# First-image load path: token rows land in their own ring chunks, double-buffered DVE rows, and a software-pipelined reorder and copy-in on the scalar engine

A Trainium2 kernel in raw Bass, reviewed for correctness before it was run.

## The reference

~~~python
import numpy as np
import jax
import jax.numpy as jnp
def _softmax(x, axis=-1):
    return jax.nn.softmax(x, axis=axis)
def _gelu(x):
    return jax.nn.gelu(x, approximate=True)
def _silu(x):
    return jax.nn.silu(x)
def _sigmoid(x):
    return jax.nn.sigmoid(x)
def _layernorm(x, axis=-1, eps=1e-5):
    m = jnp.mean(x, axis=axis, keepdims=True)
    v = jnp.var(x, axis=axis, keepdims=True)
    return (x - m) / jnp.sqrt(v + eps)
def _scatter_add(tgt, idx, src, axis=0):
    return tgt.at[idx].add(src)
def _segment_sum(src, seg, n):
    return jax.ops.segment_sum(src, seg, n)
kernel_name = 'mk_conv_preact_d2_conv_nhwc512_5986df'
def setup_inputs(seed: int = 0):
    np.random.seed(seed)
    _w = jnp.asarray
    def _rec_inputs():
        import jax
        import jax.numpy as jnp
        _gk = jax.random.key(seed)
        x = -0.000125 + 0.9999 * jax.random.normal(jax.random.fold_in(_gk, 1), (8, 64, 128, 512), jnp.float32)
        return x
    x = _rec_inputs()
    def _L0_conv_setup():
        import jax, jax.numpy as jnp
        import numpy as np
        B, T1, T2, D, O = (8, 64, 128, 512, 512)
        key = jax.random.key(seed)
        k1, k2, k3 = jax.random.split(key, 3)
        X = jax.random.normal(k1, (B, T1, T2, D), dtype=jnp.float32)
        W = jax.random.normal(k2, (D, O), dtype=jnp.float32) * (1.0 / np.sqrt(D))
        b = jax.random.normal(k3, (O,), dtype=jnp.float32) * 0.01
        return {'X': X, 'W': W, 'b': b}
    _L0_conv_all = _L0_conv_setup()
    _L0_conv_in = {k: v for k, v in _L0_conv_all.items() if k in ('W', 'b', )}
    del _L0_conv_all
    def _L1_conv_setup():
        import jax, jax.numpy as jnp
        import numpy as np
        B, T1, T2, D, O = (8, 64, 128, 512, 512)
        key = jax.random.key(seed)
        k1, k2, k3 = jax.random.split(key, 3)
        X = jax.random.normal(k1, (B, T1, T2, D), dtype=jnp.float32)
        W = jax.random.normal(k2, (D, O), dtype=jnp.float32) * (1.0 / np.sqrt(D))
        b = jax.random.normal(k3, (O,), dtype=jnp.float32) * 0.01
        return {'X': X, 'W': W, 'b': b}
    _L1_conv_all = _L1_conv_setup()
    _L1_conv_in = {k: v for k, v in _L1_conv_all.items() if k in ('W', 'b', )}
    del _L1_conv_all
    return {
        "x": x,
        "L0_conv_W": _L0_conv_in["W"],
        "L0_conv_b": _L0_conv_in["b"],
        "L1_conv_W": _L1_conv_in["W"],
        "L1_conv_b": _L1_conv_in["b"],
    }
def reference(x, L0_conv_W, L0_conv_b, L1_conv_W, L1_conv_b):
    import jax
    import jax.numpy as jnp
    def _L0_conv_ref(X, W, b):
        import jax, jax.numpy as jnp
        import numpy as np
        B, T1, T2, D, O = (8, 64, 128, 512, 512)
        return jnp.tanh(jnp.einsum('btsd,do->btso', X, W) + b)
    def _L1_conv_ref(X, W, b):
        import jax, jax.numpy as jnp
        import numpy as np
        B, T1, T2, D, O = (8, 64, 128, 512, 512)
        return jnp.tanh(jnp.einsum('btsd,do->btso', X, W) + b)
    def _gn(v, G=32, eps=1e-5):
        B_, H_, W_, C_ = v.shape
        g = v.reshape(B_, H_, W_, G, C_ // G)
        m = jnp.mean(g, axis=(1, 2, 4), keepdims=True)
        s = jnp.var(g, axis=(1, 2, 4), keepdims=True)
        return ((g - m) / jnp.sqrt(s + eps)).reshape(v.shape)
    def _ln_c(v, eps=1e-6):
        m = jnp.mean(v, axis=-1, keepdims=True)
        s = jnp.var(v, axis=-1, keepdims=True)
        return (v - m) / jnp.sqrt(s + eps)
    def _ln_t(v, eps=1e-5):
        m = jnp.mean(v, axis=-1, keepdims=True)
        s = jnp.var(v, axis=-1, keepdims=True)
        return (v - m) / jnp.sqrt(s + eps)
    def _to_tokens(v):
        B_, H_, W_, C_ = v.shape
        return v.reshape(B_, H_ * W_, C_)
    def _from_tokens(t, like):
        return t.reshape(like.shape)
    x = x + _L0_conv_ref(_gn(x), L0_conv_W, L0_conv_b)
    x = x + _L1_conv_ref(_gn(x), L1_conv_W, L1_conv_b)
    return x
_drawn_inputs = setup_inputs
def setup_inputs(seed=0):
    import zlib
    import numpy as np
    out = dict(_drawn_inputs(seed))
    spreads = {}
    factors = {'L0_conv_b': 8.0, 'L1_conv_b': 8.0}
    for name, (base, spread) in spreads.items():
        noise = np.random.default_rng([zlib.crc32(name.encode()), seed]).standard_normal(out[name].shape)
        drawn = base * np.exp(spread * noise) if base else spread * noise
        out[name] = jnp.asarray(drawn.astype(out[name].dtype))
    for name, factor in factors.items():
        out[name] = (out[name] * factor).astype(out[name].dtype)
    return out
~~~

## The kernel before

This version passed the check below.

~~~python
from contextlib import ExitStack
import concourse.bass as bass
from concourse import mybir
F32 = mybir.dt.float32
F32R = mybir.dt.float32r
ALU = mybir.AluOpType
ACT = mybir.ActivationFunctionType
P = 128
IMAGES, HEIGHT, WIDTH, CHANNELS = 8, 64, 128, 512
GROUPS = 32
PER_GROUP = CHANNELS // GROUPS
EPS = 1e-5
LAYERS = 2
TOKENS = HEIGHT * WIDTH
KT = CHANNELS // P
CHUNK = 512
CHUNKS = TOKENS // CHUNK
UNITS = LAYERS * CHUNKS
LAST = CHUNKS - 1
STEPS = KT * KT
Q = 32
QUADS = P // Q
BLOCKS = CHUNK // Q
AT_EARLY = 4
AT_L1 = (8, 13, 17, 22)
AT_IN = (8, 13, 17, 22)
THREES = CHUNKS // 3
FIRST_TURNED = KT * (THREES + 1)
BN = 6
EARLY = CHUNKS - 2
BASE = 1
def preact_conv_stack(nc, x, w0, b0, w1, b1, out):
    def quads(a):
        return a.rearrange("n h w c -> n (h w) c").rearrange("n (j b i) (q d) -> n j q i b d", b=BLOCKS, i=Q, q=QUADS)
    x_quads, out_quads = quads(x), quads(out)
    x_tokens = x[0].rearrange("h w c -> (h w) c").rearrange("(j g p) c -> j p g c", g=KT, p=P)
    with ExitStack() as ctx:
        def sb(name, shape, dt=F32):
            return ctx.enter_context(nc.sbuf_tensor(name, shape, dt))
        def psum(name, shape):
            return ctx.enter_context(nc.psum_tensor(name, shape, F32))
        def sem(name):
            return ctx.enter_context(nc.semaphore(name))
        ring = sb("ring", [P, CHUNKS, KT, CHUNK])
        w_hi = sb("w_hi", [P, LAYERS, KT, CHANNELS], F32R)
        w_lo = sb("w_lo", [P, LAYERS, KT, CHANNELS], F32R)
        x_hi = sb("x_hi", [P, KT, CHUNK], F32R)
        x_lo = sb("x_lo", [P, KT, CHUNK], F32R)
        xn = sb("xn", [P, 2, CHUNK])
        th = sb("th", [P, KT, CHUNK])
        rows_in = sb("rows_in", [P, 2, BLOCKS, KT, Q])
        rows_out = sb("rows_out", [P, 2, BLOCKS, KT, Q])
        bias = sb("bias", [P, LAYERS, KT])
        group_mean = sb("group_mean", [P, P])
        stats = sb("stats", [P, KT, (CHUNKS + 1) * BN])
        early_agg = sb("early_agg", [P, KT, 2])
        minus_early = sb("minus_early", [P, KT])
        agg = sb("agg", [P, KT, 2])
        channel_var = sb("channel_var", [P, KT])
        moments = sb("moments", [P, KT, 2])
        minus_drift = sb("minus_drift", [P, KT])
        minus_mean = sb("minus_mean", [P, KT])
        var_eps = sb("var_eps", [P, KT])
        power = sb("power", [P, 1])
        rstd = sb("rstd", [P, KT])
        shift = sb("shift", [P, KT])
        scratch = rows_out[:, 0].rearrange("p b k i -> p (b k i)").rearrange("p (k c) -> p k c", k=KT)
        token_rows = [a.rearrange("p b k i -> p (b k i)").rearrange("p (g c) -> p g c", g=KT)
                      for a in (rows_in[:, 1], rows_out[:, 1])]
        tile_rows = [ring[:, LAST - 2], ring[:, LAST - 1]]
        identity = xn[:, 0, 0:P]
        w_raw = [th[:, :, :], scratch]
        acc = [[psum(f"acc{h}{o}", [P, CHUNK]) for o in range(KT)] for h in range(2)]
        early_sums = acc[0][KT - 1]
        moment_sums = acc[1][0]
        filled = sem("filled")
        identity_ready = sem("identity_ready")
        consts = sem("consts")
        w_come = [sem(f"w_come{l}") for l in range(LAYERS)]
        bias_come = sem("bias_come")
        w_high = sem("w_high")
        w_split = sem("w_split")
        rows_come = [sem(f"rows_come{i}") for i in range(2)]
        stored = [sem(f"stored{i}") for i in range(2)]
        first_come = [sem(f"first_come{i}") for i in range(3)]
        reordered = sem("reordered")
        transposed = sem("transposed")
        copied_in = sem("copied_in")
        turned_in = sem("turned_in")
        staged = sem("staged")
        turned_out = sem("turned_out")
        xn_ready = sem("xn_ready")
        hi_ready = sem("hi_ready")
        lo_ready = sem("lo_ready")
        steps_done = sem("steps_done")
        tanh_done = sem("tanh_done")
        added = sem("added")
        agg_ready = sem("agg_ready")
        parts_ready = sem("parts_ready")
        moments_ready = sem("moments_ready")
        moments_done = sem("moments_done")
        drift_kept = sem("drift_kept")
        var_ready = sem("var_ready")
        mean_ready = sem("mean_ready")
        early_ready = sem("early_ready")
        early_done = sem("early_done")
        early_kept = sem("early_kept")
        rstd_ready = sem("rstd_ready")
        shift_ready = sem("shift_ready")
        def used(u, k, by_output):
            return STEPS * u + ((KT - 1) * KT + k + 1 if by_output else KT * (k + 1))
        def summed(u, o, by_output):
            return STEPS * u + (KT * (o + 1) if by_output else (KT - 1) * KT + o + 1)
        def tanhs(u, o):
            return KT * (u + 1) + o + 1
        def loads(n, c):
            return CHUNKS // 2 * (n - 1) + c // 2 + 1 + (n if c % 2 == 0 else 0)
        def turns(n, c, k):
            return FIRST_TURNED + KT * (CHUNKS * (n - 1) + c) + k + 1
        def copies(m, k):
            return KT * (m + 2) + k + 1
        def w_parts(l, q):
            raw = w_raw[l].rearrange("p k (q o i) -> p q k o i", q=QUADS, i=Q)[:, q]
            hi, lo = (w[:, l].rearrange("p k (o q i) -> p q k o i", q=QUADS, i=Q)[:, q] for w in (w_hi, w_lo))
            return raw, hi, lo
        block = ctx.enter_context(nc.Block())
        @block.sync
        def _(sp):
            def load_half(n, c, half):
                for q in range(QUADS):
                    sp.dma_start(rows_in[Q * q:Q * q + Q, half].rearrange("i b k d -> i b (k d)"),
                                 x_quads[n, c, q]).then_inc(rows_come[half], 16)
            def load(n, c, half):
                sp.wait_ge(turned_in, turns(n, c - 2, KT - 1))
                load_half(n, c, half)
            def load_for_dve(j, first=False):
                if not first:
                    sp.wait_ge(turned_in, KT * j)
                for q in range(QUADS):
                    sp.dma_start(rows_in[Q * q:Q * q + Q, 0].rearrange("i b k d -> i b (k d)"),
                                 x_quads[0, 3 * j, q]).then_inc(first_come[2], 16)
            def load_for_pe(j, i, first=False):
                if not first:
                    sp.wait_ge(reordered, KT * (2 * j + i - 1))
                sp.dma_start(token_rows[i], x_tokens[3 * j + 1 + i]).then_inc(first_come[i], 16)
            def load_three(j, first=False):
                load_for_dve(j, first)
                load_for_pe(j, 0, first)
                load_for_pe(j, 1, first)
            def load_w(l, w, b):
                w_quads = w.rearrange("(q k i) o -> q i k o", q=QUADS, i=Q)
                b_quads = b.rearrange("(q k i) -> q i k", q=QUADS, i=Q)
                for q in range(QUADS):
                    sp.dma_start(w_raw[l][Q * q:Q * q + Q], w_quads[q]).then_inc(w_come[l], 16)
                    with nc.allow_non_contiguous_dma(reason="one bias value per partition"):
                        sp.dma_start(bias[Q * q:Q * q + Q, l, :], b_quads[q]).then_inc(bias_come, 16)
            def store(n, c, half):
                sp.wait_ge(turned_out, BASE + KT * (CHUNKS * n + c + 1))
                for q in range(QUADS):
                    sp.dma_start(out_quads[n, c, q], rows_out[Q * q:Q * q + Q, half]
                                 .rearrange("i b k d -> i b (k d)")).then_inc(stored[half], 16)
            def load_last_early(n, first=False):
                sp.wait_ge(turned_in, FIRST_TURNED if first else turns(n - 1, LAST - 1, KT - 1))
                load_half(n, LAST, 0)
            def exchange(n, more=True):
                sp.wait_ge(staged, KT * (n + 1))
                load_half(n + 1, 0, 0)
                load(n + 1, 1, 1)
                with sp.Fori(0, CHUNKS // 2 - 1) as pair:
                    for h in range(2):
                        store(n, 2 * pair + h, h)
                        load(n + 1, 2 * pair + h + 2, h)
                store(n, LAST - 1, 0)
                if more:
                    load_last_early(n + 2)
                store(n, LAST, 1)
            for h in range(2):
                sp.sem_inc(stored[h], BASE)
            load_three(0, first=True)
            load_w(0, w0, b0)
            load_w(1, w1, b1)
            with sp.Fori(1, THREES) as j:
                load_three(j)
            load_for_dve(THREES)
            load_last_early(1, first=True)
            with sp.Fori(0, IMAGES - 2) as n:
                exchange(n)
            exchange(IMAGES - 2, False)
            with sp.Fori(0, CHUNKS // 2) as pair:
                for h in range(2):
                    store(IMAGES - 1, 2 * pair + h, h)
            for h in range(2):
                sp.wait_ge(stored[h], BASE + 16 * QUADS * IMAGES * CHUNKS // 2)
        @block.gpsimd
        def _(pool):
            pool.memset(identity, 1.0).then_inc(filled, 1)
            pool.memset(group_mean[:, :], 1.0 / PER_GROUP).then_inc(filled, 1)
            pool.memset(power[:, :], -0.5).then_inc(consts, 1)
            pool.wait_ge(filled, 1)
            pool.affine_select(out=identity, in_=identity, compare_op=ALU.is_equal, fill=0.0, base=0,
                               pattern=[[-1, P]], channel_multiplier=1).then_inc(identity_ready, 1)
            pool.wait_ge(filled, 2)
            blocks = group_mean[:, :].rearrange("p (g i) -> p g i", i=PER_GROUP)
            pool.affine_select(out=blocks, in_=blocks, compare_op=ALU.is_ge, fill=0.0, base=0,
                               pattern=[[-PER_GROUP, P // PER_GROUP], [0, PER_GROUP]],
                               channel_multiplier=1).then_inc(filled, 1)
            pool.wait_ge(filled, 3)
            pool.affine_select(out=blocks, in_=blocks, compare_op=ALU.is_ge, fill=0.0, base=PER_GROUP - 1,
                               pattern=[[PER_GROUP, P // PER_GROUP], [0, PER_GROUP]],
                               channel_multiplier=-1).then_inc(consts, 1)
            pool.wait_ge(consts, 1)
            for l in range(LAYERS):
                for q in range(QUADS):
                    raw, hi, lo = w_parts(l, q)
                    pool.wait_ge(w_high, QUADS * l + q + 1)
                    pool.tensor_tensor(lo, raw, hi.bitcast(F32), ALU.subtract).then_inc(w_split, 1)
            def scale_and_shift(stage, k):
                pool.wait_ge(var_ready, KT * stage + k + 1)
                pool.tensor_tensor(rstd[:, k:k + 1], var_eps[:, k:k + 1], power[:, :], ALU.pow)\
                    .then_inc(rstd_ready, 1)
                pool.wait_ge(rstd_ready, KT * stage + k + 1)
                pool.wait_ge(mean_ready, KT * stage + k + 1)
                pool.tensor_tensor(shift[:, k:k + 1], minus_mean[:, k:k + 1], rstd[:, k:k + 1], ALU.mult)\
                    .then_inc(shift_ready, 1)
            def add(u, chunk, o):
                pool.wait_ge(tanh_done, tanhs(u, o))
                pool.tensor_tensor(th[:, o], ring[:, chunk, o], th[:, o], ALU.add).then_inc(added, 1)
            def image(n, more):
                for k in range(KT):
                    scale_and_shift(LAYERS * n + 1, k)
                u = UNITS * n + CHUNKS
                with pool.Fori(0, LAST) as c:
                    for o in range(KT):
                        add(u + c, c, o)
                for o in range(KT):
                    if more and o == KT - 1:
                        scale_and_shift(LAYERS * (n + 1), o)
                    add(u + LAST, LAST, o)
                    if more and o < KT - 1:
                        scale_and_shift(LAYERS * (n + 1), o)
            for k in range(KT):
                scale_and_shift(0, k)
            with pool.Fori(0, IMAGES - 1) as n:
                image(n, True)
            image(IMAGES - 1, False)
        @block.tensor
        def _(pe):
            def step(u, layer, by_output, h, s, first=False):
                o, k = divmod(s, KT) if by_output else (s % KT, s // KT)
                bank = acc[h][o][:, :]
                if o == 0:
                    pe.wait_ge(lo_ready, KT * u + k + 1)
                if k == 0 and not first:
                    pe.wait_ge(tanh_done, tanhs(u - 2, o))
                cols = slice(o * P, (o + 1) * P)
                pe.matmul(bank, w_lo[:, layer, k, cols], x_hi[:, k], start=(k == 0), stop=False)
                pe.matmul(bank, w_hi[:, layer, k, cols], x_lo[:, k], start=False, stop=False)
                pe.matmul(bank, w_hi[:, layer, k, cols], x_hi[:, k], start=False,
                          stop=(k == KT - 1)).then_inc(steps_done, 1)
            def early_means(stage, last=None):
                pe.wait_ge(early_ready, KT * stage + KT)
                if last is not None:
                    pe.wait_ge(tanh_done, tanhs(last - 1, KT - 1))
                pe.matmul(early_sums[:, 0:KT], group_mean[:, :], early_agg[:, :, 0], start=True, stop=True)\
                    .then_inc(early_done, 1)
            def group_moments(stage, k, last=None):
                pe.wait_ge(moments_ready, KT * stage + k + 1)
                if k:
                    pe.wait_ge(var_ready, KT * stage + k)
                elif last is not None:
                    pe.wait_ge(tanh_done, tanhs(last, 0))
                pe.matmul(moment_sums[:, 2 * k:2 * k + 2], group_mean[:, :], moments[:, k], start=True, stop=True)\
                    .then_inc(moments_done, 1)
            def unit(u, layer, by_output, h, between, first=False):
                for s in range(STEPS):
                    step(u, layer, by_output, h, s, first)
                    for what, *args in between.get(s, ()):
                        what(*args)
            def middle(n, layer):
                with pe.Fori(0, CHUNKS // 2 - 1) as pair:
                    for i in range(2):
                        j = 2 * pair + i + 1
                        unit(UNITS * n + CHUNKS * layer + j, layer, False, 1 - i, {})
            def layer0_first(n, first=False):
                stage = LAYERS * n
                if first:
                    between = {2: [(group_moments, 0, 2)], 6: [(group_moments, 0, 3)]}
                else:
                    between = {AT_IN[2] - STEPS: [(group_moments, stage, 2)], AT_IN[3] - STEPS: [(group_moments, stage, 3)]}
                unit(UNITS * n, 0, False, 0, between, first)
            def layer0_rest(n):
                middle(n, 0)
                stage = LAYERS * n + 1
                u = UNITS * n + LAST
                unit(u, 0, True, 1,
                     {AT_EARLY: [(early_means, stage, u)], AT_L1[0]: [(group_moments, stage, 0, u)],
                      AT_L1[1]: [(group_moments, stage, 1)]})
            def layer1(n, incoming):
                stage = LAYERS * n + 1
                unit(UNITS * n + CHUNKS, 1, False, 0,
                     {AT_L1[2] - STEPS: [(group_moments, stage, 2)], AT_L1[3] - STEPS: [(group_moments, stage, 3)]})
                middle(n, 1)
                u = UNITS * n + CHUNKS + LAST
                between = {}
                if incoming:
                    stage = LAYERS * (n + 1)
                    between = {AT_EARLY: [(early_means, stage, u)], AT_IN[0]: [(group_moments, stage, 0, u)],
                               AT_IN[1]: [(group_moments, stage, 1)]}
                unit(u, 1, True, 1, between)
            def transpose_chunk(m, i):
                pe.wait_ge(reordered, KT * (m + 1))
                for k in range(KT):
                    pe.wait_ge(copied_in, copies(m - 2, k))
                    for g in range(KT):
                        done = pe.transpose(acc[i][k][:, P * g:P * g + P], tile_rows[i][:, g, P * k:P * k + P],
                                            identity)
                    done.then_inc(transposed, 1)
            pe.wait_ge(identity_ready, 1)
            with pe.Fori(0, THREES) as j:
                for i in range(2):
                    transpose_chunk(2 * j + i, i)
            pe.wait_ge(copied_in, copies(2 * THREES - 1, KT - 1))
            pe.wait_ge(consts, 2)
            early_means(0)
            group_moments(0, 0)
            group_moments(0, 1)
            pe.wait_ge(w_split, LAYERS * QUADS)
            layer0_first(0, first=True)
            with pe.Fori(0, IMAGES - 1) as n:
                layer0_rest(n)
                layer1(n, True)
                layer0_first(n + 1)
            layer0_rest(IMAGES - 1)
            layer1(IMAGES - 1, False)
        @block.scalar
        def _(act):
            def normalize(u, chunk, k, first=False):
                if not first:
                    act.wait_ge(lo_ready, KT * u + k - 1)
                act.activation(xn[:, k % 2], ring[:, chunk, k], ACT.Identity, bias=shift[:, k:k + 1],
                               scale=rstd[:, k:k + 1]).then_inc(xn_ready, 1)
            def normalize_first(u, stage, k, first=False):
                act.wait_ge(shift_ready, KT * stage + k + 1)
                normalize(u, 0, k, first)
            def high(u, k, by_output, first=False):
                act.wait_ge(xn_ready, KT * u + k + 1)
                if not first:
                    act.wait_ge(steps_done, used(u - 1, k, by_output))
                act.activation(x_hi[:, k], xn[:, k % 2], ACT.Copy).then_inc(hi_ready, 1)
            def squash(u, n, layer, chunk, h, o, by_output, behind):
                act.wait_ge(steps_done, summed(u, o, by_output))
                if behind == 0:
                    act.wait_ge(added, KT * (u - 1) + o + 1)
                elif behind == 1:
                    act.wait_ge(turned_out, BASE + KT * (CHUNKS * n + chunk - 1) + o + 1)
                act.activation(th[:, o], acc[h][o][:, :], ACT.Tanh, bias=bias[:, layer, o:o + 1])\
                    .then_inc(tanh_done, 1)
            def prepare(u, chunk):
                normalize(u, chunk, 0)
                normalize(u, chunk, 1)
                high(u, 0, False)
                high(u, 1, False)
                normalize(u, chunk, 2)
                high(u, 2, False)
            def squash_all(u, n, layer, chunk, next_chunk, h, behind):
                for o in range(KT):
                    if o == 1:
                        normalize(u + 1, next_chunk, KT - 1)
                    if o == KT - 1:
                        high(u + 1, KT - 1, False)
                    squash(u, n, layer, chunk, h, o, False, behind)
            def middle(n, layer):
                with act.Fori(0, CHUNKS // 2 - 1) as pair:
                    for i in range(2):
                        c = 2 * pair + i + 1
                        u = UNITS * n + CHUNKS * layer + c
                        prepare(u + 1, c + 1)
                        squash_all(u, n, layer, c, c + 1, 1 - i, layer)
            def first_unit(u, n, layer, first=False):
                high(u, KT - 1, True, first)
                prepare(u + 1, 1)
                squash_all(u, n, layer, 0, 1, 0, None if first else 1 - layer)
            def layer0_rest(n):
                middle(n, 0)
                u, stage = UNITS * n + LAST, LAYERS * n + 1
                squash(u, n, 0, LAST, 1, 0, True, 0)
                squash(u, n, 0, LAST, 1, 1, True, 0)
                normalize_first(u + 1, stage, 0)
                squash(u, n, 0, LAST, 1, 2, True, 0)
                high(u + 1, 0, True)
                normalize_first(u + 1, stage, 1)
                squash(u, n, 0, LAST, 1, 3, True, 0)
                high(u + 1, 1, True)
                normalize_first(u + 1, stage, 2)
                high(u + 1, 2, True)
                normalize_first(u + 1, stage, 3)
            def layer1(n, incoming):
                first_unit(UNITS * n + CHUNKS, n, 1)
                middle(n, 1)
                u, stage = UNITS * n + CHUNKS + LAST, LAYERS * (n + 1)
                if not incoming:
                    for o in range(KT):
                        squash(u, n, 1, LAST, 1, o, True, 1)
                    return
                squash(u, n, 1, LAST, 1, 0, True, 1)
                squash(u, n, 1, LAST, 1, 1, True, 1)
                normalize_first(u + 1, stage, 0)
                high(u + 1, 0, True)
                squash(u, n, 1, LAST, 1, 2, True, 1)
                normalize_first(u + 1, stage, 1)
                high(u + 1, 1, True)
                normalize_first(u + 1, stage, 2)
                high(u + 1, 2, True)
                normalize_first(u + 1, stage, 3)
                squash(u, n, 1, LAST, 1, 3, True, 1)
            def copy_in(begin, end):
                with act.Fori(begin, end) as j:
                    for i in range(2):
                        act.wait_ge(first_come[i], 16 * (j + 1))
                        for g in range(KT):
                            act.activation(tile_rows[i][:, g].rearrange("p (k q d) -> p k q d", k=KT, q=QUADS),
                                           token_rows[i][:, g].rearrange("p (q k d) -> p k q d", k=KT, q=QUADS),
                                           ACT.Copy).then_inc(reordered, 1)
                    for i in range(2):
                        act.wait_ge(transposed, KT * (2 * j + i + 1))
                        for k in range(KT):
                            act.activation(ring[:, 3 * j + 1 + i, k], acc[i][k][:, :], ACT.Copy)\
                                .then_inc(copied_in, 1)
            act.sem_inc(tanh_done, KT)
            act.sem_inc(copied_in, 2 * KT)
            copy_in(0, 2)
            act.wait_ge(bias_come, 16 * LAYERS * QUADS)
            for l in range(LAYERS):
                act.wait_ge(w_come[l], 16 * QUADS)
                for q in range(QUADS):
                    raw, hi, _ = w_parts(l, q)
                    act.activation(hi, raw, ACT.Copy).then_inc(w_high, 1)
            copy_in(2, THREES)
            for k in range(KT):
                normalize_first(0, 0, k, first=(k < 2))
                if k < KT - 1:
                    high(0, k, True, first=True)
            first_unit(0, 0, 0, first=True)
            with act.Fori(0, IMAGES - 1) as n:
                layer0_rest(n)
                layer1(n, True)
                first_unit(UNITS * (n + 1), n + 1, 0)
            layer0_rest(IMAGES - 1)
            layer1(IMAGES - 1, False)
        @block.vector
        def _(dve):
            def low(u, k):
                dve.wait_ge(hi_ready, KT * u + k + 1)
                dve.tensor_tensor(x_lo[:, k], xn[:, k % 2], x_hi[:, k].bitcast(F32), ALU.subtract)\
                    .then_inc(lo_ready, 1)
            def add(u, chunk, o):
                dve.wait_ge(tanh_done, tanhs(u, o))
                dve.tensor_tensor(ring[:, chunk, o], ring[:, chunk, o], th[:, o], ALU.add).then_inc(added, 1)
            def turn_out(u, n, chunk, half, o):
                dve.wait_ge(added, KT * u + o + 1)
                if o == 0:
                    dve.wait_ge(stored[half], BASE + 8 * QUADS * (CHUNKS * n + chunk - half))
                dve.transpose(rows_out[:, half, :, o, :], th[:, o].rearrange("p (b i) -> p b i", i=Q))\
                    .then_inc(turned_out, 1)
            def stats_of_sum(u, chunk, o):
                dve.wait_ge(added, KT * u + o + 1)
                dve.bn_stats(stats[:, o, bass.ds(chunk * BN, BN)], ring[:, chunk, o])
            def turn_in(n, chunk, half, k):
                if k == 0:
                    dve.wait_ge(rows_come[half], 16 * QUADS * loads(n, chunk))
                dve.wait_ge(added, KT * (UNITS * (n - 1) + CHUNKS + chunk) + k + 1)
                dve.transpose(ring[:, chunk, k].rearrange("p (b i) -> p b i", i=Q), rows_in[:, half, :, k, :])\
                    .then_inc(turned_in, 1)
            def stats_of_input(n, chunk, k):
                dve.wait_ge(turned_in, turns(n, chunk, k))
                dve.bn_stats(stats[:, k, bass.ds((chunk + 1) * BN, BN)], ring[:, chunk, k])
            def first_turn_in(chunk):
                dve.wait_ge(first_come[2], 16 * QUADS * (chunk // 3 + 1))
                dve.transpose(ring[:, chunk].rearrange("p k (b i) -> p k b i", i=Q),
                              rows_in[:, 0].rearrange("p b k i -> p k b i")).then_inc(turned_in, KT)
            def first_stats(chunk, k):
                j, i = divmod(chunk, 3)
                if i:
                    dve.wait_ge(copied_in, copies(2 * j + i - 1, k))
                else:
                    dve.wait_ge(turned_in, KT * j + k + 1)
                dve.bn_stats(stats[:, k, (chunk + 1) * BN:(chunk + 2) * BN], ring[:, chunk, k])
            def stage_last(n):
                dve.wait_ge(rows_come[0], 16 * QUADS * (loads(n, 0) - 1))
                dve.wait_ge(stored[0], BASE + 8 * QUADS * CHUNKS * (n - 1))
                for k in range(KT):
                    dve.transpose(scratch[:, k].rearrange("p (b i) -> p b i", i=Q), rows_in[:, 0, :, k, :])\
                        .then_inc(staged, 1)
                for k in range(KT):
                    dve.wait_ge(staged, KT * (n - 1) + k + 1)
                    dve.bn_stats(stats[:, k, CHUNKS * BN:(CHUNKS + 1) * BN], scratch[:, k])
            def aggregate_early(base):
                dve.drain()
                for k in range(KT):
                    dve.bn_aggr(early_agg[:, k], stats[:, k, base * BN:(base + EARLY) * BN]).then_inc(early_ready, 1)
            def keep_early(stage):
                dve.wait_ge(early_done, stage + 1)
                dve.tensor_scalar(minus_early[:, :], early_sums[:, 0:KT], -1.0, None, ALU.mult)\
                    .then_inc(early_kept, 1)
            def channel_moments(stage, k, base):
                dve.drain()
                dve.bn_aggr(agg[:, k], stats[:, k, base * BN:(base + CHUNKS) * BN]).then_inc(agg_ready, 1)
                if k == 0:
                    dve.wait_ge(early_kept, stage + 1)
                dve.wait_ge(agg_ready, KT * stage + k + 1)
                dve.tensor_tensor(moments[:, k, 0:1], agg[:, k, 0:1], minus_early[:, k:k + 1], ALU.add)\
                    .then_inc(parts_ready, 1)
                dve.tensor_scalar(channel_var[:, k:k + 1], agg[:, k, 1:2], EPS, None, ALU.add)\
                    .then_inc(parts_ready, 1)
                dve.wait_ge(parts_ready, 2 * (KT * stage + k + 1))
                dve.scalar_tensor_tensor(moments[:, k, 1:2], moments[:, k, 0:1], moments[:, k, 0:1],
                                         channel_var[:, k:k + 1], ALU.mult, ALU.add).then_inc(moments_ready, 1)
            def group_variance(stage, k):
                dve.wait_ge(moments_done, KT * stage + k + 1)
                dve.tensor_scalar(minus_drift[:, k:k + 1], moment_sums[:, 2 * k:2 * k + 1], -1.0, None, ALU.mult)\
                    .then_inc(drift_kept, 1)
                dve.wait_ge(drift_kept, KT * stage + k + 1)
                dve.scalar_tensor_tensor(var_eps[:, k:k + 1], minus_drift[:, k:k + 1], moment_sums[:, 2 * k:2 * k + 1],
                                         moment_sums[:, 2 * k + 1:2 * k + 2], ALU.mult, ALU.add).then_inc(var_ready, 1)
                dve.tensor_tensor(minus_mean[:, k:k + 1], minus_drift[:, k:k + 1], minus_early[:, k:k + 1], ALU.add)\
                    .then_inc(mean_ready, 1)
            def first_unit(u, n, layer, first=False):
                low(u, KT - 1)
                if layer == 0 and not first:
                    for o in range(KT):
                        turn_out(u - 1, n - 1, LAST, 1, o)
                        turn_in(n, LAST, 1, o)
                        if o:
                            low(u + 1, o - 1)
                else:
                    for k in range(KT - 1):
                        low(u + 1, k)
            def layer0_middle(n, begin, end):
                with dve.Fori(begin, end) as pair:
                    for i in range(2):
                        c = 2 * pair + i + 1
                        u = UNITS * n + c
                        add(u - 1, c - 1, 0)
                        add(u - 1, c - 1, 1)
                        low(u, KT - 1)
                        add(u - 1, c - 1, 2)
                        add(u - 1, c - 1, 3)
                        stats_of_sum(u - 1, c - 1, 0)
                        stats_of_sum(u - 1, c - 1, 1)
                        low(u + 1, 0)
                        stats_of_sum(u - 1, c - 1, 2)
                        stats_of_sum(u - 1, c - 1, 3)
                        low(u + 1, 1)
                        low(u + 1, 2)
            def layer0_rest(n, incoming):
                half = (CHUNKS // 2 - 1) // 2
                layer0_middle(n, 0, half)
                if incoming:
                    stage_last(n + 1)
                layer0_middle(n, half, CHUNKS // 2 - 1)
                u, stage = UNITS * n + LAST, LAYERS * n + 1
                aggregate_early(0)
                add(u - 1, LAST - 1, 0)
                stats_of_sum(u - 1, LAST - 1, 0)
                add(u - 1, LAST - 1, 1)
                low(u, KT - 1)
                add(u - 1, LAST - 1, 2)
                add(u - 1, LAST - 1, 3)
                keep_early(stage)
                add(u, LAST, 0)
                stats_of_sum(u, LAST, 0)
                channel_moments(stage, 0, 0)
                stats_of_sum(u - 1, LAST - 1, 1)
                group_variance(stage, 0)
                add(u, LAST, 1)
                stats_of_sum(u, LAST, 1)
                channel_moments(stage, 1, 0)
                stats_of_sum(u - 1, LAST - 1, 2)
                group_variance(stage, 1)
                low(u + 1, 0)
                add(u, LAST, 2)
                stats_of_sum(u, LAST, 2)
                channel_moments(stage, 2, 0)
                low(u + 1, 1)
                group_variance(stage, 2)
                add(u, LAST, 3)
                stats_of_sum(u - 1, LAST - 1, 3)
                stats_of_sum(u, LAST, 3)
                channel_moments(stage, 3, 0)
                low(u + 1, 2)
                group_variance(stage, 3)
            def layer1(n, incoming):
                first_unit(UNITS * n + CHUNKS, n, 1)
                for c in range(1, LAST):
                    u, h = UNITS * n + CHUNKS + c, (c - 1) % 2
                    turn_out(u - 1, n, c - 1, h, 0)
                    low(u, KT - 1)
                    if incoming:
                        turn_in(n + 1, c - 1, h, 0)
                    turn_out(u - 1, n, c - 1, h, 1)
                    if incoming:
                        turn_in(n + 1, c - 1, h, 1)
                        stats_of_input(n + 1, c - 1, 0)
                    low(u + 1, 0)
                    turn_out(u - 1, n, c - 1, h, 2)
                    if incoming:
                        turn_in(n + 1, c - 1, h, 2)
                        stats_of_input(n + 1, c - 1, 1)
                    low(u + 1, 1)
                    turn_out(u - 1, n, c - 1, h, 3)
                    if incoming:
                        turn_in(n + 1, c - 1, h, 3)
                        stats_of_input(n + 1, c - 1, 2)
                    low(u + 1, 2)
                    if incoming:
                        stats_of_input(n + 1, c - 1, 3)
                u, stage = UNITS * n + CHUNKS + LAST, LAYERS * (n + 1)
                if not incoming:
                    turn_out(u - 1, n, LAST - 1, 0, 0)
                    low(u, KT - 1)
                    for o in range(1, KT):
                        turn_out(u - 1, n, LAST - 1, 0, o)
                    for o in range(KT):
                        turn_out(u, n, LAST, 1, o)
                    return
                low(u, KT - 1)
                aggregate_early(1)
                turn_out(u - 1, n, LAST - 1, 0, 0)
                keep_early(stage)
                for k in range(KT):
                    if k == 1:
                        turn_out(u - 1, n, LAST - 1, 0, 1)
                        group_variance(stage, 0)
                    elif k == 2:
                        turn_out(u - 1, n, LAST - 1, 0, 2)
                        group_variance(stage, 1)
                        low(u + 1, 0)
                    elif k == 3:
                        low(u + 1, 1)
                        group_variance(stage, 2)
                    turn_in(n + 1, LAST - 1, 0, k)
                    stats_of_input(n + 1, LAST - 1, k)
                    channel_moments(stage, k, 1)
                low(u + 1, 2)
                group_variance(stage, 3)
                turn_out(u - 1, n, LAST - 1, 0, 3)
            dve.sem_inc(turned_out, BASE)
            for c in range(LAST - 1):
                if c % 3 == 0:
                    first_turn_in(c)
                for k in range(KT):
                    first_stats(c, k)
            aggregate_early(1)
            first_turn_in(LAST)
            for k in range(KT):
                if k == 0:
                    keep_early(0)
                first_stats(LAST - 1, k)
                if k:
                    group_variance(0, k - 1)
                first_stats(LAST, k)
                channel_moments(0, k, 1)
                if k:
                    low(0, k - 1)
            group_variance(0, KT - 1)
            dve.wait_ge(w_split, LAYERS * QUADS)
            first_unit(0, 0, 0, first=True)
            with dve.Fori(0, IMAGES - 1) as n:
                layer0_rest(n, True)
                layer1(n, True)
                first_unit(UNITS * (n + 1), n + 1, 0)
            layer0_rest(IMAGES - 1, False)
            layer1(IMAGES - 1, False)
def kernel(**inputs):
    import numpy as _np
    import concourse.bacc as _bacc
    from concourse import mybir as _mybir
    from concourse.bass_utils import run_bass_kernel_spmd as _run
    nc = _bacc.Bacc("TRN2", target_bir_lowering=False, num_devices=1, dynamic_dma_scratch_size=1024)
    arrays, args = {}, []
    for name in ("x", "L0_conv_W", "L0_conv_b", "L1_conv_W", "L1_conv_b"):
        a = _np.ascontiguousarray(inputs[name])
        arrays[f"in_{name}"] = a
        args.append(nc.dram_tensor(f"in_{name}", a.shape, _mybir.dt.from_np(a.dtype), kind="ExternalInput").ap())
    shape = (IMAGES, HEIGHT, WIDTH, CHANNELS)
    args.append(nc.dram_tensor("out", shape, _mybir.dt.float32, kind="ExternalOutput").ap())
    preact_conv_stack(nc, *args)
    result = _run(nc, [arrays], core_ids=[0])
    return result.results[0]["out"]
~~~

## The change

The change speeds up the loading of image 0. Token-major chunks meant for the PE transpose now go by DMA straight into the ring chunk they will finally occupy, so up to four can be in flight. That frees both halves of `rows_in` to double-buffer the chunks that the vector engine turns. The scalar engine reorders chunk m+1 before it copies out chunk m, so PE transposes overlap its work. The weight loads move behind the second group of three chunks.

~~~diff
--- before.py
+++ after.py
@@ -64,11 +64,11 @@
         power = sb("power", [P, 1])
         rstd = sb("rstd", [P, KT])
         shift = sb("shift", [P, KT])
         scratch = rows_out[:, 0].rearrange("p b k i -> p (b k i)").rearrange("p (k c) -> p k c", k=KT)
-        token_rows = [a.rearrange("p b k i -> p (b k i)").rearrange("p (g c) -> p g c", g=KT)
-                      for a in (rows_in[:, 1], rows_out[:, 1])]
-        tile_rows = [ring[:, LAST - 2], ring[:, LAST - 1]]
+        tile_rows = [a.rearrange("p (g c) -> p g c", g=KT)
+                     for a in (rows_out[:, 1].rearrange("p b k i -> p (b k i)"),
+                               ring[:, LAST].rearrange("p k t -> p (k t)"))]
         identity = xn[:, 0, 0:P]
         w_raw = [th[:, :, :], scratch]
         acc = [[psum(f"acc{h}{o}", [P, CHUNK]) for o in range(KT)] for h in range(2)]
         early_sums = acc[0][KT - 1]
@@ -81,9 +81,10 @@
         w_high = sem("w_high")
         w_split = sem("w_split")
         rows_come = [sem(f"rows_come{i}") for i in range(2)]
         stored = [sem(f"stored{i}") for i in range(2)]
-        first_come = [sem(f"first_come{i}") for i in range(3)]
+        dve_rows_come = [sem(f"dve_rows_come{i}") for i in range(2)]
+        pe_rows_come = [sem(f"pe_rows_come{i}") for i in range(4)]
         reordered = sem("reordered")
         transposed = sem("transposed")
         copied_in = sem("copied_in")
         turned_in = sem("turned_in")
@@ -118,8 +119,10 @@
         def turns(n, c, k):
             return FIRST_TURNED + KT * (CHUNKS * (n - 1) + c) + k + 1
         def copies(m, k):
             return KT * (m + 2) + k + 1
+        def pe_chunk(m):
+            return 3 * (m // 2) + 1 + m % 2
         def w_parts(l, q):
             raw = w_raw[l].rearrange("p k (q o i) -> p q k o i", q=QUADS, i=Q)[:, q]
             hi, lo = (w[:, l].rearrange("p k (o q i) -> p q k o i", q=QUADS, i=Q)[:, q] for w in (w_hi, w_lo))
             return raw, hi, lo
@@ -132,22 +135,23 @@
                                  x_quads[n, c, q]).then_inc(rows_come[half], 16)
             def load(n, c, half):
                 sp.wait_ge(turned_in, turns(n, c - 2, KT - 1))
                 load_half(n, c, half)
-            def load_for_dve(j, first=False):
-                if not first:
-                    sp.wait_ge(turned_in, KT * j)
+            def load_for_dve(j):
+                if j > 1:
+                    sp.wait_ge(turned_in, KT * (j - 1))
                 for q in range(QUADS):
-                    sp.dma_start(rows_in[Q * q:Q * q + Q, 0].rearrange("i b k d -> i b (k d)"),
-                                 x_quads[0, 3 * j, q]).then_inc(first_come[2], 16)
-            def load_for_pe(j, i, first=False):
-                if not first:
-                    sp.wait_ge(reordered, KT * (2 * j + i - 1))
-                sp.dma_start(token_rows[i], x_tokens[3 * j + 1 + i]).then_inc(first_come[i], 16)
-            def load_three(j, first=False):
-                load_for_dve(j, first)
-                load_for_pe(j, 0, first)
-                load_for_pe(j, 1, first)
+                    sp.dma_start(rows_in[Q * q:Q * q + Q, j % 2].rearrange("i b k d -> i b (k d)"),
+                                 x_quads[0, 3 * j, q]).then_inc(dve_rows_come[j % 2], 16)
+            def load_for_pe(m):
+                if m > 3:
+                    sp.wait_ge(reordered, KT * (m - 3))
+                c = pe_chunk(m)
+                sp.dma_start(ring[:, c], x_tokens[c]).then_inc(pe_rows_come[m % 4], 16)
+            def load_three(j):
+                load_for_dve(j)
+                load_for_pe(2 * j)
+                load_for_pe(2 * j + 1)
             def load_w(l, w, b):
                 w_quads = w.rearrange("(q k i) o -> q i k o", q=QUADS, i=Q)
                 b_quads = b.rearrange("(q k i) -> q i k", q=QUADS, i=Q)
                 for q in range(QUADS):
@@ -175,13 +179,13 @@
                     load_last_early(n + 2)
                 store(n, LAST, 1)
             for h in range(2):
                 sp.sem_inc(stored[h], BASE)
-            load_three(0, first=True)
-            load_w(0, w0, b0)
-            load_w(1, w1, b1)
-            with sp.Fori(1, THREES) as j:
+            for j in range(THREES):
                 load_three(j)
+                if j == 1:
+                    load_w(0, w0, b0)
+                    load_w(1, w1, b1)
             load_for_dve(THREES)
             load_last_early(1, first=True)
             with sp.Fori(0, IMAGES - 2) as n:
                 exchange(n)
@@ -412,31 +416,35 @@
                 normalize_first(u + 1, stage, 2)
                 high(u + 1, 2, True)
                 normalize_first(u + 1, stage, 3)
                 squash(u, n, 1, LAST, 1, 3, True, 1)
-            def copy_in(begin, end):
-                with act.Fori(begin, end) as j:
-                    for i in range(2):
-                        act.wait_ge(first_come[i], 16 * (j + 1))
-                        for g in range(KT):
-                            act.activation(tile_rows[i][:, g].rearrange("p (k q d) -> p k q d", k=KT, q=QUADS),
-                                           token_rows[i][:, g].rearrange("p (q k d) -> p k q d", k=KT, q=QUADS),
-                                           ACT.Copy).then_inc(reordered, 1)
-                    for i in range(2):
-                        act.wait_ge(transposed, KT * (2 * j + i + 1))
-                        for k in range(KT):
-                            act.activation(ring[:, 3 * j + 1 + i, k], acc[i][k][:, :], ACT.Copy)\
-                                .then_inc(copied_in, 1)
+            def reorder(m):
+                act.wait_ge(pe_rows_come[m % 4], 16 * (m // 4 + 1))
+                rows = ring[:, pe_chunk(m)]
+                for g in range(KT):
+                    act.activation(tile_rows[m % 2][:, g].rearrange("p (k q d) -> p k q d", k=KT, q=QUADS),
+                                   rows[:, g].rearrange("p (q k d) -> p k q d", k=KT, q=QUADS),
+                                   ACT.Copy).then_inc(reordered, 1)
+            def copy_in(m):
+                for k in range(KT):
+                    act.wait_ge(transposed, KT * m + k + 1)
+                    act.activation(ring[:, pe_chunk(m), k], acc[m % 2][k][:, :], ACT.Copy).then_inc(copied_in, 1)
             act.sem_inc(tanh_done, KT)
             act.sem_inc(copied_in, 2 * KT)
-            copy_in(0, 2)
+            reorder(0)
+            for m in range(4):
+                reorder(m + 1)
+                copy_in(m)
             act.wait_ge(bias_come, 16 * LAYERS * QUADS)
             for l in range(LAYERS):
                 act.wait_ge(w_come[l], 16 * QUADS)
                 for q in range(QUADS):
                     raw, hi, _ = w_parts(l, q)
                     act.activation(hi, raw, ACT.Copy).then_inc(w_high, 1)
-            copy_in(2, THREES)
+            for m in range(4, 2 * THREES):
+                if m + 1 < 2 * THREES:
+                    reorder(m + 1)
+                copy_in(m)
             for k in range(KT):
                 normalize_first(0, 0, k, first=(k < 2))
                 if k < KT - 1:
                     high(0, k, True, first=True)
@@ -474,11 +482,14 @@
             def stats_of_input(n, chunk, k):
                 dve.wait_ge(turned_in, turns(n, chunk, k))
                 dve.bn_stats(stats[:, k, bass.ds((chunk + 1) * BN, BN)], ring[:, chunk, k])
             def first_turn_in(chunk):
-                dve.wait_ge(first_come[2], 16 * QUADS * (chunk // 3 + 1))
+                j = chunk // 3
+                dve.wait_ge(dve_rows_come[j % 2], 16 * QUADS * (j // 2 + 1))
+                if chunk == LAST:
+                    dve.wait_ge(transposed, KT * 2 * THREES)
                 dve.transpose(ring[:, chunk].rearrange("p k (b i) -> p k b i", i=Q),
-                              rows_in[:, 0].rearrange("p b k i -> p k b i")).then_inc(turned_in, KT)
+                              rows_in[:, j % 2].rearrange("p b k i -> p k b i")).then_inc(turned_in, KT)
             def first_stats(chunk, k):
                 j, i = divmod(chunk, 3)
                 if i:
                     dve.wait_ge(copied_in, copies(2 * j + i - 1, k))
~~~

## The check

The check is the build for the chip, then a run in the instruction-level simulator with its race detector on. The run must end, and the outputs must be finite and agree with the reference within bounds. The ways it can end:

A. it passes
B. a data race: two accesses to the same memory (SBUF, PSUM or DRAM) that nothing orders, a PSUM bank conflict among them
C. a semaphore race: a wait that different increments can meet, or an increment or clear that is not ordered with a wait and can change what the wait sees
D. deadlock or hang: instructions wait on each other for ever, whether the build finds the cycle, the simulator stops, or the run times out
E. NaN or inf turns up in an output or on the way
F. wrong values: finite, but they differ from the reference by more than the check allows
G. a read of memory that was never written or still holds another tile's data, or an access out of bounds
H. the build refuses the kernel: no space, an operand or instruction that the hardware rules do not allow, or a check of the builder such as low-precision accumulation
I. the chip stops the program with an error

## The review, before the run

Image 0 has 16 chunks. DVE turns 0, 3, 6, 9, 12, 15 (j = 0..5). PE takes m = 0..9, and `pe_chunk` gives 1, 2, 4, 5, 7, 8, 10, 11, 13, 14, so every chunk is covered once.

**Least trusted: ring[:, LAST] as reorder scratch.** `tile_rows[1]` is now chunk 15's own home. ACT writes it for odd m, PE reads it, and DVE finally overwrites it in `first_turn_in(LAST)`. That call waits `transposed >= KT * 2 * THREES` = 40. PE signals 4 per chunk over 10 chunks, exactly 40, and PE only transposes after ACT's `reordered`. Both earlier users are ordered before the overwrite.

**In-place ring chunks.** `reorder(m)` reads all of `ring[:, pe_chunk(m)]`, and `copy_in(m)` then overwrites it piece by piece. PE starts chunk m only at `reordered >= KT * (m + 1)`, and `copy_in` waits `transposed >= KT * m + k + 1`. All four row reads are therefore finished before the first write. DVE statistics wait on `copied_in`. The DMA is the first writer of each chunk, and chunks 13 and 14 are no longer scratch.

**tile_rows reuse.** `reorder(m+1)` overwrites the tile that PE read for m-1. On ACT it follows `copy_in(m-1)`, whose last wait is `transposed >= KT * m`, so all 16 transposes of m-1 are done. `tile_rows[0]` is `rows_out[:, 1]`. Its next writer is `turn_out` in layer 1, long after DVE's own wait for 40.

**PSUM.** The per-k wait lets ACT read `acc[i][k]` while PE fills `acc[i][k+1]`. Each is a full 2 KiB bank, so they do not collide. Reuse at m+2 is guarded by `copies(m - 2, k)` at PE's m. The total is 8 + 40 = 48 = `copies(9, 3)`.

**DMA semaphores.**
- `pe_rows_come[m % 4]` gets one DMA per wait. Load m waits `reordered >= KT * (m - 3)`, meaning reorder m-4 is complete, so its predecessor on that semaphore has landed and been consumed.
- `dve_rows_come[j % 2]` needs 64·(j//2 + 1). Chunk 15 (j = 5) needs 192, supplied by j = 1, 3, 5.
- Load j waits `turned_in >= KT * (j - 1)`, which covers turn j-2, the last reader of that half.

**Handover to image 1.** `load_last_early(1, first=True)` waits 24 = six turns of 4 before touching `rows_in[:, 0]`. `load(1, 1, 1)` waits `turns(1, -1, 3)` = 24, which covers chunk 15's read of half 1. The `rows_come` counts are unchanged.

**Deadlock.** SP issues in order:
- Load j = 2 needs turn 0 only.
- Load j = 3 needs turn of chunk 3, which follows statistics of chunk 2 and so needs copy m = 1.
- Load j = 4 needs turn of chunk 6, which needs copy m = 3. On ACT that follows `reorder(4)`, whose DMA was already issued under j = 2.
- Load j = 5 needs turn of chunk 9, which needs copy m = 5. That follows `reorder(6)`, issued under j = 3.
- Turn of chunk 12 needs copy m = 7. That follows `reorder(8)`, issued under j = 4.
- The weight DMAs wait for nothing and come before j = 2. ACT reaches `bias_come` and `w_come` only after m = 3, and `reorder(4)` does not depend on weights.

No cycle was found.

**Weights staging.** `w_raw` uses `th` and `rows_out[:, 0]`; neither is touched by the new load path.

**Identity.** It lives in `xn[:, 0]`. The first `normalize` follows `copy_in(9)`, whose last wait is `transposed >= 40`.

**Shapes and layout.** `ring[:, c]` is [128, 4, 512], the shape of `x_tokens[c]`. The (q k d) to (k q d) permutation is the same as before, with d = 32. Every reorder fills all four g rows, so PE reads no unwritten bytes.

**Space and numerics.** No SBUF tensor is added, three semaphores are added, and the arithmetic is unchanged. No reference to `first_come` or `token_rows` remains.

A 93%, B 2.5%, C 1%, D 1.5%, E 0.3%, F 0.7%, G 0.4%, H 0.5%, I 0.1%.

Forecast: A

## The result

The version passed the check.

## An earlier try

An earlier version of this change failed with a data race:

~~~text
RaceCondition: Single-core race (core 0)
WRITE(ring) without proper synchronization with prior op READ(ring) which is PE instruction #145, but this WRITE is only synchronized with PE instructions through #144.
Prior Instruction I-952 :  PE Matmult wait:S[copied_in]>=R[PE_tmp_949] out=[dt.float32@acc10_set:[[512, 128], [1, 128]]] in=[dt.float32@xn_set:[[1024, 128], [1, 128]], dt.float32@ring_set+30720:[[32768, 128], [1, 128]]] start_tensor_calc=True stop_tensor_calc=True is_transpose=True tile_size=(128, 128) tile_position=(0, 0) 
Current Instruction I-3890 : DVE StreamTranspose out=[dt.float32@ring_set+30720:[[32768, 128], [1, 2048]]] in=[dt.float32@rows_in_set+2048:[[4096, 128], [32, 4], [128, 16], [1, 32]]]  update:S[turned_in]+=4
~~~

From that version to this one:

~~~diff
--- before.py
+++ after.py
@@ -485,6 +485,8 @@
             def first_turn_in(chunk):
                 j = chunk // 3
                 dve.wait_ge(dve_rows_come[j % 2], 16 * QUADS * (j // 2 + 1))
+                if chunk == LAST:
+                    dve.wait_ge(transposed, KT * 2 * THREES)
                 dve.transpose(ring[:, chunk].rearrange("p k (b i) -> p k b i", i=Q),
                               rows_in[:, j % 2].rearrange("p b k i -> p k b i")).then_inc(turned_in, KT)
             def first_stats(chunk, k):
~~~

## Why

**The last ring chunk, lent out as scratch.** This is the place that decides the result. `tile_rows[1]` now views `ring[:, LAST]`. ACT writes it for odd m, PE reads it in the transposes, and DVE later overwrites all of it in `first_turn_in(LAST)`. Two lines in `first_turn_in` order that overwrite:

`if chunk == LAST:`
`dve.wait_ge(transposed, KT * 2 * THREES)`

The value is 4 · 2 · 5 = 40. PE raises `transposed` once per k, four times per chunk, over ten chunks, so it reaches exactly 40 when the last transpose is done. ACT's writes are covered too, because PE starts chunk m only after `pe.wait_ge(reordered, KT * (m + 1))`.

The earlier try lacked only these two lines, and the race detector refused it. Offset 30720 is 15 · 2048, which is chunk 15. `acc10` is `acc[1][0]`, so the reader is a transpose of an odd m.

The gap can be counted. Before that turn, DVE's latest wait on this path is in `first_stats(13, 3)`. Chunk 13 is m = 8, so the wait is `copies(8, 3)` = 44. ACT's increment to 44 follows its wait for `transposed` at 36, which is nine chunks of 16 transposes, or 144. The message says the write is synchronized with PE only through #144, and the unordered read is #145. This fits the first transpose of m = 9. A wait for 36 would have added nothing, and a wait above 40 would never be met (neither was run).

The new wait closes no cycle. SP issues every PE load before `load_for_dve(THREES)`, and nothing that the ten transposes need waits for chunk 15's turn.

**The two reorder tiles.** `reorder(m + 1)` overwrites the tile that PE read for m − 1. On ACT it follows `copy_in(m - 1)`, whose last wait is `transposed` at 4m, so those reads are finished. Running the reorder two chunks ahead would overwrite the tile of m while PE may still be reading it (not run).

**Ring chunks used in place.** `copy_in(m)` overwrites the rows that `reorder(m)` read. `transposed` cannot pass 4m before all four `reordered` increments of m have arrived.

**DMA semaphores.** Each PE chunk is loaded once, so `sp.wait_ge(reordered, KT * (m - 3))` protects the semaphore rather than a buffer. It lets load m join `pe_rows_come[m % 4]` only after load m − 4 has landed and been read. The Trainium skill's DMA page says that two DMAs in flight on one semaphore can satisfy a wait before the earlier one has fully landed. With that wait removed, this would be possible here (not run). `dve_rows_come` alternates in the same way: load j waits for turn j − 2, the previous user of its half.

**PSUM.** `copy_in` waits per k, so ACT can read `acc[i][k]` while PE fills `acc[i][k+1]`. Bank reuse two chunks later is held by `copies(m - 2, k)`.

**Not settled.** The race and its repair are shown by two runs that differ in two lines. The other orderings rest on the passing run and on the counts above; no run removes them one at a time. Whether the change is faster is not shown.

## On a chip

A simulator pass leaves open the chip's own timing and whether the new overlap saves time; nothing shown measures either. ACT can read one accumulator while PE writes another, and the Trainium skill's PSUM page says that two engines on one bank and quadrant at the same time raise a collision error on the chip. The code gives each accumulator 512 fp32 per partition, a full bank's worth, so they stay apart as long as each is placed in a bank of its own.

## The review in hindsight

The forecast was right, and it started from the right place. The review named `ring[:, LAST]` as least trusted and closed it with "PE signals 4 per chunk over 10 chunks, exactly 40". The earlier try confirms that this wait is what separates a pass from a race. The step from PE's wait on `reordered` back to ACT's writes was also correct.

There are two small gaps. Of the waits in SP's chunk loads, the deadlock walk lists only those in `load_for_dve`; the `reordered` waits in `load_for_pe` appear under semaphores but are not traced for a cycle. They are harmless: load m needs `reorder(m - 4)`, whose row DMA SP issued two groups earlier.

The walk also does not ask whether DVE's new wait on `transposed` could close a cycle. Code order answers it: every PE load comes before `load_for_dve(THREES)`, and no PE transpose needs chunk 15's turn.

## What to carry to other kernels

When a buffer's final home is lent out as scratch, list every engine that reads or writes the scratch and check that the final writer waits for the last of those accesses. Work out what the final writer already knows from its earlier waits: here that was one chunk short, and the race detector named the first transpose after it. When loads are deepened to several in flight, give each in-flight slot its own semaphore and reuse it only after the previous load on it has been consumed.
